# A change to a kernel

A Trainium2 kernel in raw Bass. Each change is traced through the code before it is run; then its result is given, and at the end why.

## The reference

~~~python
import numpy as np
import jax
import jax.numpy as jnp
def _softmax(x, axis=-1):
    return jax.nn.softmax(x, axis=axis)
def _gelu(x):
    return jax.nn.gelu(x, approximate=True)
def _silu(x):
    return jax.nn.silu(x)
def _sigmoid(x):
    return jax.nn.sigmoid(x)
def _layernorm(x, axis=-1, eps=1e-05):
    m = jnp.mean(x, axis=axis, keepdims=True)
    v = jnp.var(x, axis=axis, keepdims=True)
    return (x - m) / jnp.sqrt(v + eps)
def _scatter_add(tgt, idx, src, axis=0):
    return tgt.at[idx].add(src)
def _segment_sum(src, seg, n):
    return jax.ops.segment_sum(src, seg, n)
kernel_name = 'mk_adj_preln_d1_adj_r2_eeea70'
def setup_inputs(seed: int=0):
    np.random.seed(seed)
    _w = jnp.asarray
    def _rec_inputs():
        import jax
        import jax.numpy as jnp
        _gk = jax.random.key(seed)
        x = -0.0005207 + 1.001 * jax.random.normal(jax.random.fold_in(_gk, 1), (4096, 128), jnp.float32)
        _a = jax.random.bernoulli(jax.random.fold_in(_gk, 2), 0.00195312, (4096, 4096))
        adj = _a.astype(jnp.int32)
        return (x, adj)
    x, adj = _rec_inputs()
    def _L0_gnn_setup():
        import jax, jax.numpy as jnp
        import numpy as np
        ALPHA = 0.2
        MASK_VAL = -9000000000000000.0
        key = jax.random.key(seed)
        k1, k2, k3, k4 = jax.random.split(key, 4)
        N, Fin, Fout = (4096, 128, 128)
        h = jax.random.normal(k1, (N, Fin), dtype=jnp.float32)
        adj = jax.random.randint(k2, (N, N), 0, 2, dtype=jnp.int32)
        W = jax.random.normal(k3, (Fin, Fout), dtype=jnp.float32) * 0.06
        a = jax.random.normal(k4, (2 * Fout, 1), dtype=jnp.float32) * 0.06
        return {'h': h, 'adj': adj, 'W': W, 'a': a}
    _L0_gnn_all = _L0_gnn_setup()
    _L0_gnn_in = {k: v for k, v in _L0_gnn_all.items() if k in ('W', 'a')}
    del _L0_gnn_all
    return {'x': x, 'adj': adj, 'L0_gnn_W': _L0_gnn_in['W'], 'L0_gnn_a': _L0_gnn_in['a']}
def reference(x, adj, L0_gnn_W, L0_gnn_a):
    import jax
    import jax.numpy as jnp
    def _L0_gnn_ref(h, adj, W, a):
        import jax, jax.numpy as jnp
        import numpy as np
        ALPHA = 0.2
        MASK_VAL = -9000000000000000.0
        Fout = W.shape[1]
        Wh = h @ W
        a1, a2 = (a[:Fout, 0], a[Fout:, 0])
        e = (Wh @ a1)[:, None] + (Wh @ a2)[None, :]
        e = jnp.where(e > 0, e, ALPHA * e)
        e = jnp.where(adj > 0, e, MASK_VAL)
        attention = jax.nn.softmax(e, axis=1)
        h_prime = attention @ Wh
        return jax.nn.elu(h_prime)
    h = jnp.maximum(_layernorm(x, axis=-1), 0.0)
    x = x + _L0_gnn_ref(h, adj, L0_gnn_W, L0_gnn_a)
    return x
_drawn_inputs = setup_inputs
def setup_inputs(seed=0):
    import zlib
    import numpy as np
    out = dict(_drawn_inputs(seed))
    spreads = {}
    factors = {}
    for name, (base, spread) in spreads.items():
        noise = np.random.default_rng([zlib.crc32(name.encode()), seed]).standard_normal(out[name].shape)
        drawn = base * np.exp(spread * noise) if base else spread * noise
        out[name] = jnp.asarray(drawn.astype(out[name].dtype))
    for name, factor in factors.items():
        out[name] = (out[name] * factor).astype(out[name].dtype)
    return out
~~~

## The kernel

This version passes the check below. Parts that the changes do not touch are left out, as marked.

~~~python
from contextlib import ExitStack
import math
import concourse.bass as bass
from concourse import mybir
ALU = mybir.AluOpType
ACT = mybir.ActivationFunctionType
AX = mybir.AxisListType
F32 = mybir.dt.float32
F16 = mybir.dt.float16
BF16 = mybir.dt.bfloat16
I32 = mybir.dt.int32
U32 = mybir.dt.uint32
U8 = mybir.dt.uint8
P = 128
BT = 4
BLOCK = BT * P
CT = 2 * BT
CHUNK = CT * P
EPS = 1e-5
ALPHA = 0.2
B = 1.0 - ALPHA
LOG_WEIGHT = 7.5 * math.log(2.0)
LOG_VALUE = 10.0 * math.log(2.0)
SEED = 2.0 ** -50
WEIGHT_RANGE = (0.6, 60000.0)
VALUE_SQUARES = 60000.0 ** 2
VALUE_RMS = 4.0
MASKED = 9e15
RING = 4
QUARTER = 32
WORDS = 4
PT = 3
def bass_graph_attention(nc: bass.Bass, x: bass.AP, adj: bass.AP, w: bass.AP, a: bass.AP, out: bass.AP):
    N, F = x.shape
    T = N // P
    NB = N // BLOCK
    G = NB // 2
    C = N // CHUNK
    U = NB
    NA = U + U // 2
    LOADS = [*range(U)] + [n for i in range(4) for n in (U + i, NA + i)] + [*range(NA + 4, C * U)]
    AT = [LOADS.index(n) for n in range(C * U)]
    FILLED = [len([m for m in LOADS[:AT[n] + 1] if AT[m] % RING == AT[n] % RING and (m < NA) == (n < NA)]) for n in range(C * U)]
    V = F + 1
    W2 = F + 2
    VP = 160
    LO, HI = 0, 1
    BANKS = ((0, 3), (3, 6), (6, 8))
# ... lines 49 to 53 left out
    x_lin = x.rearrange("(c p t) f -> c p (t f)", p=P, t=CT)
    out_lin = out.rearrange("(c p t) f -> c p (t f)", p=P, t=CT)
    adj_set = adj.rearrange("(c h r t) (s k j) -> c s h k r t j", h=4, r=QUARTER, t=CT, k=4, j=BLOCK)
    adj_rows_v = adj.rearrange("(b p q) j -> b p q j", p=P, q=BT)
    out_rows_v = out.rearrange("(b p q) f -> b p q f", p=P, q=BT)
    with ExitStack() as ctx:
        def sb(name, shape, dt):
            return ctx.enter_context(nc.sbuf_tensor(name, shape, dt))
        def ps(name, shape, dt):
            return ctx.enter_context(nc.psum_tensor(name, shape, dt))
        def sem(name):
            return ctx.enter_context(nc.semaphore(name))
# ... lines 66 to 74 left out
        val = sb("val", [P, T, 2, VP], F16)
        val_flat = val[:].rearrange("p t e v -> p (t e v)")
        val_word = val_flat.bitcast(F32).rearrange("p (t e v) -> p t e v", t=T, e=2)
        wh_sb = sb("wh_sb", [P, T, W2], F32)
        second = sb("second", [P, 4 * CHUNK], F32)
        h_t = second[:, 0:2 * CHUNK].rearrange("p (b i) -> p b i", b=4)
        v32 = second[:, 2 * CHUNK:4 * CHUNK].rearrange("p (g t f) -> p g t f", g=2, t=CT)
        num = sb("num", [P, CT, V], F32)
        hp = sb("hp", [P, CT, F], F32)
        neg = sb("neg", [P, CT, F], F32)
        pos = v32[:, 0]
        w_sb = sb("w_sb", [P, W2], F32)
        wa_t = sb("wa_t", [P, W2], F32)
        a_sb = sb("a_sb", [2, F], F32)
        ident = sb("ident", [P, P], F32)
        ident_b = sb("ident_b", [P, P], BF16)
        log_weight = sb("log_weight", [P, 1], F32)
        log_value = sb("log_value", [P, 1], F32)
        step_bias = sb("step_bias", [P, 1], F32)
        warm = sb("warm", [P, 1], F32)
        stats = sb("stats", [P, T, 6], F32)
        twice = sb("twice", [P, T], F32)
        apart = sb("apart", [P, T], F32)
        spread_sq = sb("spread_sq", [P, T], F32)
        var4 = sb("var4", [P, T], F32)
        half_rstd = sb("half_rstd", [P, T], F32)
        minus_half = sb("minus_half", [P, CT], F32)
        gq = sb("gq", [P, 2, T], F32)
        gq_hi = sb("gq_hi", [P, 2, T], F32)
        gq_word = sb("gq_word", [P, 2, T], F32)
        dv = sb("dv", [P, T], F32)
        seed_row = sb("seed_row", [P, V], F32)
        rz = sb("rz", [P, CT], F32)
        ones = sb("ones", [P, 1], F32)
        squares = sb("squares", [P, G], F32)
        in_range = sb("in_range", [P, 2 * T + G], F32)
        above_low = sb("above_low", [P, 2 * T], F32)
        check = sb("check", [P, 2], F32)
        outside = sb("outside", [1, 2], F32)
        general = sb("general", [1, 1], I32)
        slot = [raw[:, s].rearrange("p t j -> p (t j)") for s in range(RING)]
        adj_rows = slot[1]
        score = slot[2].bitcast(F32)
        keep = slot[3].bitcast(F32)
        weights_t = keep.rearrange("p (t i) -> p t i", i=P)
        f2_row = g_row[:]
        row_max = sb("row_max", [P, 2], F32)
        row_sum = sb("row_sum", [P, 2], F32)
        x_tile, res_tile, hp_tile, pos_tile, neg_tile = hn[:, 0, 0], hn[:, 0, 1], hn[:, 0, 2], hn[:, 0, 3], hn[:, 1, 0]
        acc = ps("acc", [P, 4, 512], F32)
        mask_t = ps("mask_t", [P, 2, 2, 512], F32)
        aux = acc[:, 3, :]
        words_h = words[:].bitcast(F16).rearrange("p s (i e) -> p s i e", e=2)
        gq_word_h = gq_word[:].bitcast(F16).rearrange("p u (t e) -> p u t e", e=2)
        mask_pairs = mask[:].bitcast(BF16).rearrange("p s t (j h) -> p s t j h", h=2)
        maskt_pairs = mask_t[:].bitcast(BF16)
        maskt_quads = mask_t[:].rearrange("p s h x -> p s (h x)").bitcast(U32)
        maskt_fourths = mask_t[:].rearrange("p s h x -> p s (h x)").bitcast(U8).rearrange("p s (i e) -> p s e i", e=4)
        set_bytes = [second[:].bitcast(U8).rearrange("p (h t j) -> p h t j", h=RING, t=CT), mask]
        set_quads = [second[:].bitcast(U32), mask[:].rearrange("p h t j -> p (h t j)").bitcast(U32)]
        maskt_bytes = mask_t[:].bitcast(U8).rearrange("p s h (i e) -> p s h i e", e=2)
        def acc_tile(t):
            return acc[:, t // PT, (t % PT) * V:(t % PT + 1) * V]
        def acc_bank(k):
            t0, t1 = BANKS[k]
            return acc[:, k, 0:(t1 - t0) * V].rearrange("p (t v) -> p t v", v=V)
        def projected(bank, n):
            return bank[:, 0:n * W2].rearrange("p (t f) -> p t f", f=W2)
        def group(g):
            return slice(g * CT, (g + 1) * CT)
        def turned_bank(b):
            return mask_t[:, 1, b % 2, :]
        def rows_of(c):
            t0 = T * VP // 2 + c % 2 * CHUNK
            return val_flat.bitcast(F32)[:, t0:t0 + CHUNK].rearrange("p (t f) -> p t f", f=F)
        x_in = [sem(f"x_in{b}") for b in range(NB)]
        w_in = sem("w_in")
        raw_in = [[sem(f"raw_in{s}_{k}") for k in range(2)] for s in range(RING)]
        set_in = [sem(f"set_in{h}") for h in range(RING)]
        set_turned = sem("set_turned")
        pad_clear = sem("pad_clear")
        pad_ready = sem("pad_ready")
        val_moved = [sem(f"val_moved{k}") for k in range(2)]
        rows_in = [sem(f"rows_in{c}") for c in range(C)]
        first_bytes = sem("first_bytes")
        act_bytes = sem("act_bytes")
        turned = sem("turned")
        words_ready = sem("words_ready")
        words_free = sem("words_free")
        acc_done = sem("acc_done")
        acc_free = sem("acc_free")
        ident_ready = sem("ident_ready")
        consts = sem("consts")
        warm_ready = sem("warm_ready")
        dve_chain = sem("dve_chain")
        mean_in = sem("mean_in")
        var_ready = sem("var_ready")
        rstd_ready = sem("rstd_ready")
        hn_dve = sem("hn_dve")
        hn_act = sem("hn_act")
        hn_pool = sem("hn_pool")
        wt_ps = sem("wt_ps")
        wt_ready = sem("wt_ready")
        wa_ps = sem("wa_ps")
        wa_ready = sem("wa_ready")
        ht_ps = sem("ht_ps")
        ht_ready = sem("ht_ready")
        wh_ps = sem("wh_ps")
        wh_ready = sem("wh_ready")
        exps_ready = sem("exps_ready")
        word_ready = sem("word_ready")
        v32_first = sem("v32_first")
        v32_ready = sem("v32_ready")
        vh_ready = sem("vh_ready")
        vl_first = sem("vl_first")
        vl_ready = sem("vl_ready")
        z_ready = sem("z_ready")
        spread_ps = sem("spread_ps")
        grow_ready = sem("grow_ready")
        wh_sum = sem("wh_sum")
        mean_ps = sem("mean_ps")
        mean_ready = sem("mean_ready")
        rz_ready = sem("rz_ready")
        hp_ready = sem("hp_ready")
        neg_ready = sem("neg_ready")
        pos_ready = sem("pos_ready")
        ex_ready = sem("ex_ready")
        sum_ready = sem("sum_ready")
        res_ready = sem("res_ready")
        less_one = sem("less_one")
        last_rz = sem("last_rz")
        last_pos = sem("last_pos")
        last_ex = sem("last_ex")
        last_res = sem("last_res")
        out_done = sem("out_done")
        squares_ready = sem("squares_ready")
        check_ready = sem("check_ready")
        check_ps = sem("check_ps")
        act_done = sem("act_done")
        pool_done = sem("pool_done")
        general_ready = sem("general_ready")
        gen_spread = sem("gen_spread")
        gen_row = sem("gen_row")
        gen_in = sem("gen_in")
        gen_step = sem("gen_step")
        gen_max = sem("gen_max")
        gen_exp = sem("gen_exp")
        gen_turned = sem("gen_turned")
        gen_copied = sem("gen_copied")
        gen_prod = sem("gen_prod")
        gen_neg = sem("gen_neg")
        gen_elu = sem("gen_elu")
        gen_res = sem("gen_res")
        gen_out = sem("gen_out")
        GEN_STEPS = 10
        OUT_DMAS = C - 1 + 3
        SP_QUARTERS, ACT_QUARTERS = (0, 1), (2, 3)
        block = ctx.enter_context(nc.Block())
        def wait_bank(engine, c, k):
            if k < 2:
                engine.wait_ge(acc_done, 2 * c + k + 1)
            else:
                engine.wait_ge(words_free, U * BT * (c + 1))
        @block.sync
        def _(sp):
            def load_x(b):
                sp.dma_start(x_sb[:, b * BT:(b + 1) * BT, :], x_v[b]).then_inc(x_in[b], 16)
            def load_raw(n, k):
                rows = adj_v[0, k, n] if n < U else adj_lin[n // U, n % U][:, k * BT:(k + 1) * BT]
                i = AT[n] % RING
                sp.dma_start(raw[:, i, k * BT:(k + 1) * BT], rows).then_inc(raw_in[i][k], 16)
            def load_set(n):
                i = AT[n] % RING
                for k in SP_QUARTERS:
                    sp.dma_start(raw[k * QUARTER:(k + 1) * QUARTER, i], adj_set[n // U, n % U // 4, n % 4, k]).then_inc(set_in[i], 16)
            def move_values(b):
                k = b // 4
                sp.dma_start(val_set[b % 4 * QUARTER:(b % 4 + 1) * QUARTER, 16 * k:16 * k + 16].rearrange("p (l q) e v -> p l (q e v)", l=4),
                             val[:, b * BT:(b + 1) * BT].rearrange("p q e v -> p (q e v)")).then_inc(val_moved[k], 16)
            def load_rows(c):
                if c == 0:
                    sp.dma_start(rows_of(c).rearrange("p (b q) f -> p b (q f)", b=2), x_v[0:2].rearrange("b p q f -> p b (q f)")).then_inc(rows_in[c], 16)
                else:
                    sp.dma_start(rows_of(c).rearrange("p t f -> p (t f)"), x_lin[c]).then_inc(rows_in[c], 16)
            for b in range(4):
                load_x(b)
            load_raw(0, 0)
            for b in range(4, 6):
                load_x(b)
            load_raw(0, 1)
            for b in range(6, NB):
                load_x(b)
            for at in range(1, C * U):
                n = LOADS[at]
                if n >= NA:
                    sp.wait_ge(act_bytes, 2 * (at - RING) + 1)
                    load_set(n)
                else:
                    for k in range(2):
                        if (at, k) == (RING, 0):
                            sp.wait_ge(first_bytes, 1)
                        elif at >= RING:
                            sp.wait_ge(act_bytes, 2 * (at - RING) + (k if LOADS[at - RING] < NA else 1))
                        load_raw(n, k)
                if at == U + 1:
                    sp.wait_ge(vl_first, 2)
                    sp.wait_ge(vl_ready, G - 1)
                    sp.wait_ge(pad_ready, 2)
                    sp.wait_ge(ht_ps, NB)
                    for b in range(4, NB):
                        move_values(b)
                if at == U + 3:
                    for b in range(4):
                        move_values(b)
                if at == U + 4:
                    sp.wait_ge(words_free, 6 * BT)
                    sp.wait_ge(val_moved[1], 4 * 16)
                    load_rows(0)
                if at == 2 * U:
                    sp.wait_ge(words_free, U * BT)
                    load_rows(1)
                if at == 22:
                    sp.wait_ge(out_done, 16)
                    load_rows(2)
            sp.wait_ge(out_done, 2 * 16)
            load_rows(C - 1)
            last = out_lin[C - 1].rearrange("p (t f) -> p t f", f=F)
            for k, (t0, t1) in enumerate(BANKS):
                sp.wait_ge(last_res, k + 1)
                sp.dma_start(last[:, t0:t1], rows_of(C - 1)[:, t0:t1]).then_inc(out_done, 16)
            sp.wait_ge(general_ready, 1)
            with sp.If(sp.value_load(general[0:1, 0:1], min_val=0, max_val=1) > 0):
                sp.wait_ge(out_done, 16 * OUT_DMAS)
                with sp.Fori(0, NB) as b:
                    with sp.Fori(0, BT) as q:
                        sp.wait_ge(gen_res, b * BT + q + 1)
                        sp.nop(nofuse=True)
                        sp.dma_start(adj_rows, adj_rows_v[bass.ds(b, 1), :, bass.ds(q, 1)].rearrange("g p q j -> (g p q) j")
                                     ).then_inc(gen_in, 16)
                        sp.dma_start(x_tile, x_v[bass.ds(b, 1), :, bass.ds(q, 1)].rearrange("g p q f -> (g p q) f")
                                     ).then_inc(gen_in, 16)
                        sp.wait_ge(gen_res, b * BT + q + 2)
                        sp.nop(nofuse=True)
                        sp.dma_start(out_rows_v[bass.ds(b, 1), :, bass.ds(q, 1)].rearrange("g p q f -> (g p q) f"), res_tile
                                     ).then_inc(gen_out, 16)
                        sp.wait_ge(gen_out, (b * BT + q + 1) * 16)
                        sp.nop(nofuse=True)
            sp.wait_ge(out_done, 16 * OUT_DMAS)
        @block.gpsimd
        def _(pool):
            nc.gpsimd.memset(ident[:], 0.0).then_inc(ident_ready, 1)
            pool.wait_ge(ident_ready, 1)
            nc.gpsimd.affine_select(out=ident[:], in_=ident[:], compare_op=ALU.not_equal, fill=1.0, base=0,
                                    pattern=[[-1, P]], channel_multiplier=1).then_inc(ident_ready, 1)
            pool.wait_ge(ident_ready, 2)
            nc.gpsimd.tensor_copy(ident_b[:], ident[:]).then_inc(ident_ready, 1)
            nc.gpsimd.memset(ones[:], 1.0)
            nc.gpsimd.memset(seed_row[:], SEED).then_inc(consts, 1)
            nc.gpsimd.memset(val_word[:, :, :, V // 2:VP // 2], 0.0).then_inc(pad_clear, 1)
            pool.sem_inc(hp_ready, 1)
            def inverse_deviation(i, t0, t1):
                pool.wait_ge(var_ready, i + 1)
                nc.gpsimd.tensor_tensor(half_rstd[:, t0:t1], var4[:, t0:t1], minus_half[:, 0:t1 - t0], ALU.pow).then_inc(rstd_ready, 1)
            def centre(b):
                pool.wait_ge(mean_in, b // 2 + 2)
                pool.wait_ge(ht_ps, b - 1)
                for q in range(2, BT):
                    t = b * BT + q
                    last = nc.gpsimd.tensor_scalar(hn[:, b % 2, q], x_sb[:, t], -2.0, twice[:, t:t + 1], ALU.mult, ALU.add)
                last.then_inc(hn_pool, 1)
            def weigh(g):
                pool.wait_ge(z_ready, 2)
                if g == 2:
                    pool.wait_ge(vl_first, 2)
                if g == 3:
                    pool.wait_ge(vl_ready, 1)
                nc.gpsimd.tensor_tensor(v32[:, g % 2], wh_sb[:, group(g), 0:F],
                                        dv[:, group(g)].unsqueeze(2).broadcast_to([P, CT, F]), ALU.mult).then_inc(v32_ready, 1)
                pool.wait_ge(vh_ready, g + 2)
                nc.gpsimd.tensor_tensor(val[:, group(g), 1, 0:F], v32[:, g % 2], val[:, group(g), 0, 0:F], ALU.subtract
                                        ).then_inc(vl_ready, 1)
            inverse_deviation(0, 0, BT)
            inverse_deviation(1, BT, CT)
            for g in range(1, G):
                centre(2 * g)
                centre(2 * g + 1)
                inverse_deviation(g + 1, g * CT, (g + 1) * CT)
            for g in range(1, G):
                weigh(g)
            total = hp
            nc.gpsimd.tensor_tensor(total[:], wh_sb[:, group(0), 0:F], wh_sb[:, group(1), 0:F], ALU.add).then_inc(wh_sum, 1)
            for g in range(2, G):
                pool.wait_ge(wh_sum, g - 1)
                nc.gpsimd.tensor_tensor(total[:], total[:], wh_sb[:, group(g), 0:F], ALU.add).then_inc(wh_sum, 1)
            for i, n in enumerate((4, 2, 1)):
                pool.wait_ge(wh_sum, G - 1 + i)
                nc.gpsimd.tensor_tensor(total[:, 0:n], total[:, 0:n], total[:, n:2 * n], ALU.add).then_inc(wh_sum, 1)
            def tail(c):
                pool.wait_ge(rz_ready, c + 1)
                nc.gpsimd.tensor_tensor(hp[:], num[:, :, 0:F], rz[:].unsqueeze(2).broadcast_to([P, CT, F]), ALU.mult
                                        ).then_inc(hp_ready, 1)
                pool.wait_ge(hp_ready, c + 2)
                pool.nop(nofuse=True)
                nc.gpsimd.tensor_scalar(neg[:], hp[:], 0.0, None, ALU.min).then_inc(neg_ready, 1)
                pool.wait_ge(pos_ready, c + 1)
                pool.wait_ge(rows_in[c], 16)
                nc.gpsimd.tensor_tensor(hp[:], hp[:], rows_of(c), ALU.add).then_inc(sum_ready, 1)
                pool.wait_ge(res_ready, c + 1)
            pool.wait_ge(squares_ready, G)
            pool.wait_ge(mean_ps, 1)
            for c in range(C - 1):
                tail(c)
            pool.wait_ge(rows_in[C - 1], 16)
            nc.gpsimd.tensor_scalar(hp[:], rows_of(C - 1), -1.0, None, ALU.add).then_inc(less_one, 1)
            pool.drain().then_inc(pool_done, 1)
        @block.scalar
        def _(act):
            act.dma_start(w_sb[:, 0:F], w).then_inc(w_in, 16)
            act.dma_start(a_sb[:], a.rearrange("(k o) e -> k (o e)", k=2)).then_inc(w_in, 16)
            act.wait_ge(consts, 6)
            nc.scalar.activation(warm[:], warm[:], ACT.Exp).then_inc(warm_ready, 1)
            def centre(b):
                act.wait_ge(mean_in, b + 1 if b < 2 else b // 2 + 2)
                if b >= 2:
                    act.wait_ge(ht_ps, b - 1)
                for q in range(2) if b >= 2 else range(2, BT):
                    t = b * BT + q
                    last = nc.scalar.activation(hn[:, b % 2, q], x_sb[:, t], ACT.Identity, scale=-2.0, bias=twice[:, t:t + 1])
                last.then_inc(hn_act, 1)
            def rectify(b):
                act.wait_ge(ht_ps, b + 1)
                if b >= 4:
                    act.wait_ge(wh_ps, 3 * (b // 2 - 2) + 3)
                nc.scalar.activation(h_t[:, b % 4], turned_bank(b), ACT.Relu, scale=-1.0).then_inc(ht_ready, 1)
            def exponentials(g0, g1):
                act.wait_ge(wh_ready, 3 * g1)
                tt = slice(g0 * CT, g1 * CT)
                f1, f2 = (wh_sb[:, tt, F + u] for u in range(2))
                for row, f, scale, bias in ((gq[:, 0, tt], f1, -B, log_weight), (gq[:, 1, tt], f2, B, log_weight),
                                            (dv[:, tt], f2, ALPHA, log_value)):
                    nc.scalar.activation(row, f, ACT.Exp, scale=scale, bias=bias[:, 0:1]).then_inc(exps_ready, 1)
            def high_values(g, t0, t1):
                if g == 0:
                    act.wait_ge(v32_first, t1 // BT)
                else:
                    act.wait_ge(v32_ready, g)
                nc.scalar.copy(val[:, g * CT + t0:g * CT + t1, 0, 0:F], v32[:, g % 2, t0:t1]).then_inc(vh_ready, 1)
            def to_bytes(c, u, k):
                n = c * U + u
                i = AT[n] % RING
                act.wait_ge(raw_in[i][k], FILLED[n] * 16)
                if n >= RING:
                    act.wait_ge(turned, n - RING + 1)
                nc.scalar.activation(mask[:, u % RING, k * BT:(k + 1) * BT], raw[:, i, k * BT:(k + 1) * BT], ACT.Sign,
                                     scale=1.0, bias=step_bias[:, 0:1]).then_inc(act_bytes, 1)
            def set_to_bytes(n):
                i, h, slot_in = (n - NA) // 4, n % 4, AT[n] % RING
                act.wait_ge(set_in[slot_in], 64 * FILLED[n])
                if i == 0:
                    act.wait_ge(vl_ready, G - 1)
                    act.wait_ge(wh_ps, 3 * G)
                elif i == 1:
                    act.wait_ge(turned, U + h + 1)
                else:
                    act.wait_ge(set_turned, 4 * (i - 1))
                for k in range(2):
                    nc.scalar.activation(set_bytes[i % 2][:, h, k * BT:(k + 1) * BT], raw[:, slot_in, k * BT:(k + 1) * BT], ACT.Sign,
                                         scale=1.0, bias=step_bias[:, 0:1]).then_inc(act_bytes, 1)
            def load_set(at):
                if at >= C * U or LOADS[at] < NA:
                    return
                n, i = LOADS[at], at % RING
                act.wait_ge(act_bytes, 2 * (at - RING) + 1)
                for k in ACT_QUARTERS:
                    act.dma_start(raw[k * QUARTER:(k + 1) * QUARTER, i], adj_set[n // U, n % U // 4, n % 4, k]).then_inc(set_in[i], 16)
            def row_copy(g, k):
                act.wait_ge(spread_ps, 2 * g + k + 1)
                if g == 0:
                    nc.scalar.copy(g_row[:, k * 512:(k + 1) * 512], mask_t[:, 0, k, :]).then_inc(grow_ready, 1)
                else:
                    nc.scalar.copy(g_row[:, g * CHUNK:(g + 1) * CHUNK].rearrange("p (l q k h) -> p k l q h", l=2, q=BT, k=2)[:, k],
                                   aux.rearrange("p (q h l) -> p l q h", q=BT, l=2)).then_inc(grow_ready, 1)
            def square(g):
                if g >= 1:
                    act.wait_ge(squares_ready, g)
                nc.scalar.activation(neg[:], val[:, group(g), 0, 0:F], ACT.Square, accum_out=squares[:, g:g + 1]
                                     ).then_inc(squares_ready, 1)
            centre(0)
            centre(1)
            act.wait_ge(wt_ps, 1)
            nc.scalar.copy(wa_t[:], aux[:, 0:W2]).then_inc(wt_ready, 1)
            rectify(0)
            act.wait_ge(wa_ps, 1)
            nc.scalar.copy(w_sb[:, F:W2], aux[:, F:W2]).then_inc(wa_ready, 1)
            rectify(1)
            centre(2)
            centre(3)
            exponentials(0, 1)
            rectify(2)
            rectify(3)
            row_copy(0, 0)
            row_copy(0, 1)
            high_values(0, 0, BT)
            to_bytes(0, 0, 1)
            centre(4)
            centre(5)
            rectify(4)
            rectify(5)
            high_values(0, BT, CT)
            centre(6)
            centre(7)
            to_bytes(0, 1, 0)
            rectify(6)
            rectify(7)
            to_bytes(0, 1, 1)
            exponentials(1, G)
            to_bytes(0, 2, 0)
            to_bytes(0, 2, 1)
            high_values(1, 0, CT)
            to_bytes(0, 3, 0)
            high_values(2, 0, CT)
            to_bytes(0, 3, 1)
            high_values(3, 0, CT)
            for i in range(2 * (G - 1)):
                row_copy(1 + i // 2, i % 2)
                to_bytes(0, 4 + i // 2, i % 2)
            load_set(U + 1)
            to_bytes(0, 7, 0)
            to_bytes(0, 7, 1)
            act.wait_ge(vh_ready, 2 + G - 1)
            for g in range(G):
                square(g)
            def tail(c):
                act.wait_ge(neg_ready, c + 1)
                nc.scalar.activation(hp[:], hp[:], ACT.Relu).then_inc(pos_ready, 1)
                nc.scalar.activation(neg[:], neg[:], ACT.Exp).then_inc(ex_ready, 1)
            def store(c):
                act.wait_ge(res_ready, c + 1)
                if c == 0:
                    act.dma_start(out_v[c].rearrange("p b q f -> p b (q f)"),
                                  rows_of(c).rearrange("p (b q) f -> p b (q f)", b=2)).then_inc(out_done, 16)
                else:
                    act.dma_start(out_lin[c], rows_of(c).rearrange("p t f -> p (t f)")).then_inc(out_done, 16)
            for at in range(U, C * U):
                n = LOADS[at]
                if n < NA:
                    for k in range(2):
                        to_bytes(1, n % U, k)
                else:
                    set_to_bytes(n)
                load_set(at - 1 + RING)
                if at == 14:
                    tail(0)
                if at == 16:
                    store(0)
                if at == 23:
                    tail(1)
                if at == 27:
                    store(1)
            tail(2)
            store(2)
            nc.scalar.activation(warm[:], warm[:], ACT.Exp).then_inc(warm_ready, 1)
            act.drain().then_inc(act_done, 1)
            for k, (t0, t1) in enumerate(BANKS):
                act.wait_ge(last_rz, k + 1)
                if k < 2:
                    for t in range(t0, t1):
                        last = nc.scalar.activation(pos[:, t], num[:, t, 0:F], ACT.Relu, scale=rz[:, t:t + 1])
                    last.then_inc(last_pos, 1)
                for t in range(t0, t1):
                    last = nc.scalar.activation(neg[:, t], num[:, t, 0:F], ACT.Exp, scale=rz[:, t:t + 1])
                last.then_inc(last_ex, 1)
            act.wait_ge(general_ready, 1)
            with act.If(act.value_load(general[0:1, 0:1], min_val=0, max_val=1) > 0):
                act.sem_inc(gen_row, 1)
                with act.Fori(0, T) as t:
                    act.wait_ge(gen_spread, t + 1)
                    nc.scalar.copy(f2_row[:, bass.ds(t * P, P)], acc[:, 1, 0:P]).then_inc(gen_row, 1)
                with act.Fori(0, T) as t:
                    act.wait_ge(gen_max, t + 1)
                    nc.scalar.activation(score, score, ACT.Exp, bias=row_max[:, 1:2], accum_out=row_sum[:, 0:1]
                                         ).then_inc(gen_exp, 1)
                    act.wait_ge(gen_neg, t + 1)
                    nc.scalar.activation(neg_tile, neg_tile, ACT.Exp).then_inc(gen_elu, 1)
        @block.vector
        def _(dve):
            links = [0]
            def link(ins):
                links[0] += 1
                ins.then_inc(dve_chain, 1)
                dve.wait_ge(dve_chain, links[0])
            nc.vector.memset(log_weight[:], LOG_WEIGHT).then_inc(consts, 1)
            nc.vector.memset(log_value[:], LOG_VALUE).then_inc(consts, 1)
            nc.vector.memset(step_bias[:], -0.5).then_inc(consts, 1)
            nc.vector.memset(warm[:], 0.0).then_inc(consts, 1)
            nc.vector.memset(minus_half[:], -0.5).then_inc(consts, 1)
            def row_halves(b):
                dve.wait_ge(x_in[b], 16)
                for t in range(b * BT, (b + 1) * BT):
                    last = nc.vector.bn_stats(stats[:, t, :], x_sb[:, t, :])
                return last
            def moments(i, t0, t1):
                tt = slice(t0, t1)
                nc.vector.tensor_tensor(twice[:, tt], stats[:, tt, 1], stats[:, tt, 4], ALU.add).then_inc(mean_in, 1)
                link(nc.vector.tensor_tensor(apart[:, tt], stats[:, tt, 1], stats[:, tt, 4], ALU.subtract))
                nc.vector.scalar_tensor_tensor(spread_sq[:, tt], stats[:, tt, 2], F * EPS, stats[:, tt, 5], ALU.add, ALU.add)
                link(nc.vector.tensor_tensor(apart[:, tt], apart[:, tt], apart[:, tt], ALU.mult))
                nc.vector.scalar_tensor_tensor(var4[:, tt], spread_sq[:, tt], 4.0 / F, apart[:, tt], ALU.mult, ALU.add
                                               ).then_inc(var_ready, 1)
            def centre(b):
                dve.wait_ge(mean_in, b + 1)
                for q in range(2):
                    t = b * BT + q
                    last = nc.vector.tensor_scalar(hn[:, b % 2, q], x_sb[:, t], -2.0, twice[:, t:t + 1], ALU.mult, ALU.add)
                last.then_inc(hn_dve, 1)
            def keep_projected(g, k):
                t0, t1 = BANKS[k]
                tt = slice(g * CT + t0, g * CT + t1)
                dve.wait_ge(wh_ps, 3 * g + k + 1)
                dve.wait_ge(rstd_ready, g + 2 if g else 1 + (t1 > BT))
                nc.vector.tensor_tensor(wh_sb[:, tt], projected(acc[:, k, :], t1 - t0),
                                        half_rstd[:, tt].unsqueeze(2).broadcast_to([P, t1 - t0, W2]), ALU.mult).then_inc(wh_ready, 1)
            def make_words(g0, g1, exps):
                tt = slice(g0 * CT, g1 * CT)
                dve.wait_ge(exps_ready, exps - 1)
                link(nc.vector.tensor_scalar(gq_hi[:, :, tt].bitcast(U32), gq[:, :, tt].bitcast(U32), 0xFFFFE000, None,
                                             ALU.bitwise_and))
                nc.vector.tensor_copy(gq_word_h[:, :, tt, HI], gq_hi[:, :, tt]).then_inc(word_ready, 1)
                nc.vector.tensor_tensor(gq_word_h[:, :, tt, LO], gq[:, :, tt], gq_hi[:, :, tt], ALU.subtract).then_inc(word_ready, 1)
            def split_weights_sums(g0, g1, exps):
                tt = slice(g0 * CT, g1 * CT)
                dve.wait_ge(exps_ready, exps)
                dve.wait_ge(pad_clear, 1)
                link(nc.vector.tensor_copy(val[:, tt, 0, F], dv[:, tt]))
                nc.vector.tensor_tensor(val[:, tt, 1, F], dv[:, tt], val[:, tt, 0, F], ALU.subtract).then_inc(z_ready, 1)
                dve.wait_ge(word_ready, 4 if g0 else 2)
                nc.vector.tensor_copy(val_word[:, tt, 0, V // 2 + 1], gq_word[:, 1, tt]).then_inc(pad_ready, 1)
            def first_values(k):
                tt = slice(k * BT, (k + 1) * BT)
                dve.wait_ge(exps_ready, 3)
                nc.vector.tensor_tensor(v32[:, 0, tt], wh_sb[:, tt, 0:F], dv[:, tt].unsqueeze(2).broadcast_to([P, BT, F]), ALU.mult
                                        ).then_inc(v32_first, 1)
            def first_low_values(k):
                tt = slice(k * BT, (k + 1) * BT)
                dve.wait_ge(vh_ready, k + 1)
                nc.vector.tensor_tensor(val[:, tt, 1, 0:F], v32[:, 0, tt], val[:, tt, 0, 0:F], ALU.subtract).then_inc(vl_first, 1)
            def turn_set(n):
                i, m = (n - NA) // 4, n % 4
                if m == 0:
                    dve.wait_ge(act_bytes, 2 * AT[n + 3] + 1)
                dve.wait_ge(words_ready, 4 * (n - 1))
                nc.vector.transpose(maskt_quads[:, n % 2].rearrange("p (t h r) -> p t h r", h=4, r=QUARTER),
                                    set_quads[i % 2].rearrange("p (h t j m) -> p m t h j", h=4, t=CT, m=4)[:, m]).then_inc(set_turned, 1)
            def weights(c, u, q):
                n = c * U + u
                if q == 0:
                    if n < NA:
                        dve.wait_ge(turned, n + 1)
                    else:
                        dve.wait_ge(set_turned, n - NA + 1)
                        if n in (NA, 2 * U):
                            dve.wait_ge(val_moved[u // 4], 4 * 16)
                if n >= 1:
                    dve.wait_ge(words_free, 4 * n + q - WORDS + 1)
                t = u * BT + q
                if n < NA:
                    word, bytes_t = gq_word[:, 1, t:t + 1], maskt_bytes[:, u % 2, q // 2, :, q % 2]
                else:
                    word, bytes_t = word_set[:, t, 0, V // 2 + 1:V // 2 + 2], maskt_fourths[:, u % 2, q]
                nc.vector.scalar_tensor_tensor(words[:, q], g_row[:, c * CHUNK:(c + 1) * CHUNK], word, bytes_t, ALU.max, ALU.mult
                                               ).then_inc(words_ready, 1)
            def take_sums(c):
                dve.wait_ge(hp_ready, c + 1)
                for k, (t0, t1) in enumerate(BANKS):
                    wait_bank(dve, c, k)
                    nc.vector.tensor_tensor(num[:, t0:t1], acc_bank(k), seed_row[:].unsqueeze(1).broadcast_to([P, t1 - t0, V]), ALU.add
                                            ).then_inc(acc_free, 1)
                dve.wait_ge(acc_free, 3 * c + 3)
                nc.vector.reciprocal(rz[:], num[:, :, F]).then_inc(rz_ready, 1)
            def result(c):
                dve.wait_ge(ex_ready, c + 1)
                dve.wait_ge(sum_ready, c + 1)
                nc.vector.scalar_tensor_tensor(rows_of(c), neg[:], -1.0, hp[:], ALU.add, ALU.add
                                               ).then_inc(res_ready, 1)
            for b in range(2):
# ... lines 660 to 704 left out
            for c in range(1, C):
                dve.wait_ge(grow_ready, 2 * c + 2)
                for u in range(U):
                    for q in range(BT):
# ... lines 709 to 712 left out
                        if (u, q) == (0, 2):
                            take_sums(c - 1)
                        if (u, q) == ((3, 2) if c == 1 else (4, 3)):
                            result(c - 1)
            dve.wait_ge(squares_ready, G)
            W = 2 * T
# ... lines 719 to 724 left out
            def last_result(k):
                t0, t1 = BANKS[k]
                dve.wait_ge(last_ex, k + 1)
                nc.vector.scalar_tensor_tensor(rows_of(C - 1)[:, t0:t1], neg[:, t0:t1], 1.0, hp[:, t0:t1], ALU.min, ALU.add
                                               ).then_inc(last_res, 1)
            dve.wait_ge(less_one, 1)
# ... lines 731 to 757 left out
                    def then(ins):
                        step[0] += 1
                        ins.then_inc(gen_step, 1)
                        dve.wait_ge(gen_step, t * GEN_STEPS + step[0])
# ... lines 762 to 787 left out
        def _(pe):
            pe.wait_ge(ident_ready, 3)
            pe.wait_ge(consts, 6)
            def turn_x(b):
                pe.wait_ge(hn_act, b + 1)
                if b < 2:
                    pe.wait_ge(hn_dve, b + 1)
                else:
                    pe.wait_ge(hn_pool, b - 1)
                    pe.wait_ge(ht_ready, b - 1)
                for q in range(BT):
                    last = nc.tensor.transpose(turned_bank(b)[:, q * P:(q + 1) * P], hn[:, b % 2, q], ident[:])
                last.then_inc(ht_ps, 1)
            def project(g, k):
                t0, t1 = BANKS[k]
                pe.wait_ge(ht_ready, 2 * g + 1 + (t1 > BT))
                if g >= 1:
                    pe.wait_ge(wh_ready, 3 * (g - 1) + k + 1)
                bank = projected(acc[:, k, :], PT)
                for t in range(t0, t1):
                    last = nc.tensor.matmul(bank[:, t - t0], h_t[:, (2 * g + t // BT) % 4, (t % BT) * P:(t % BT + 1) * P], w_sb[:],
                                            start=True, stop=True)
                last.then_inc(wh_ps, 1)
            def spread_words(g, k):
                pe.wait_ge(word_ready, 4 if g else 2)
                bank = mask_t[:, 0, k, :] if g == 0 else aux
                for q in range(BT):
                    t = g * CT + k * BT + q
                    last = nc.tensor.transpose(bank[:, q * P:(q + 1) * P], gq_word[:, 0, t:t + 1].broadcast_to([P, P]), ident[:])
                last.then_inc(spread_ps, 1)
            def turn(c, u):
                n = c * U + u
                pe.wait_ge(act_bytes, 2 * AT[n] + 1)
                if n >= 2:
                    pe.wait_ge(words_ready, 4 * (n - 1))
                for h in range(2):
                    for t in range(CT):
                        last = nc.tensor.transpose(maskt_pairs[:, u % 2, h, t * P:(t + 1) * P], mask_pairs[:, u % RING, t, :, h], ident_b[:])
                last.then_inc(turned, 1)
            def product(c, u, q):
# ... lines 828 to 831 left out
                if n in (NA, 2 * U) and q == 0:
                    pe.wait_ge(val_moved[u // 4], 4 * 16)
                v = val if n < NA else val_set
                for t in range(CT):
                    if first and t % PT == 0:
                        if c == 0:
                            pe.wait_ge(wh_ready, 3 * (G - 1) + t // PT + 1)
                        else:
                            pe.wait_ge(acc_free, 3 * (c - 1) + t // PT + 1)
                    high = words_h[:, q, t * P:(t + 1) * P, HI]
# ... lines 842 to 862 left out
            def keep_awake(n):
                for _ in range(n):
                    nc.tensor.matmul(mask_t[:, 0, 0, :], ident_b[:], ident_b[:].unsqueeze(1).broadcast_to([P, BT, P]), start=True, stop=True)
# ... lines 866 to 923 left out
            for c in range(1, C):
                for u in range(U):
                    if (c, u) == (C - 1, U - 1):
                        last_product()
                    else:
                        if c * U + u + 1 < NA:
                            turn(c, u + 1)
# ... lines 931 to 954 left out
_INS = ['x', 'adj', 'L0_gnn_W', 'L0_gnn_a']
_OUTS = [((4096, 128), 'float32')]
def kernel(**inputs):
# ... lines 958 to 963 left out
    for name in _INS:
        a = _np.ascontiguousarray(inputs[name])
        arrays[f"in_{name}_dram"] = a
        args.append(nc.dram_tensor(f"in_{name}_dram", a.shape, _mybir.dt.from_np(a.dtype), kind="ExternalInput").ap())
    for i, (shape, dtype) in enumerate(_OUTS):
        dt = _mybir.dt.from_np(_np.dtype(dtype))
        args.append(nc.dram_tensor(f"out_{i}_dram", shape, dt, kind="ExternalOutput").ap())
# ... lines 971 to 975 left out
~~~

## The check

Each version is built for the chip and then run in the instruction-level simulator with its race detector on. The run must end, and the outputs must be finite and agree with the reference within bounds. A version can fail by a data race, a semaphore race, a deadlock, NaN or inf, wrong values, a read of memory that it has not written, or a refusal by the build. The simulator fills memory that was never written with NaN and refuses most reads of bytes that still belong to an earlier tile.

## Change 1, to the kernel above

~~~diff
--- before.py
+++ after.py
@@ -228,7 +228,7 @@
         gen_out = sem("gen_out")
         GEN_STEPS = 10
         OUT_DMAS = C - 1 + 3
-        SP_QUARTERS, ACT_QUARTERS = (0, 1), (2, 3)
+        SP_QUARTERS, ACT_QUARTERS = (0, 2, 1, 3), ()
         block = ctx.enter_context(nc.Block())
         def wait_bank(engine, c, k):
             if k < 2:
~~~

### Trace

1. The diff has one hunk. `SP_QUARTERS, ACT_QUARTERS` goes from `(0, 1), (2, 3)` to `(0, 2, 1, 3), ()`. It touches the two `load_set` functions, the ring `raw[:, i]`, the source view `adj_set`, and the semaphores `set_in[i]` and `act_bytes`. No shape, tile or PSUM bank changes.

2. Constants. N=4096, T=32, NB=8, G=4, C=4, U=8, NA=12. LOADS = 0..7, 8, 12, 9, 13, 10, 14, 11, 15, 16..31. Set loads (n≥12) sit at at=9, 11, 13, 15, then 16..31. The slot is at % 4.

3. Does every partition quarter still get written? SP's `load_set(n)` loops `for k in SP_QUARTERS` into `raw[k * QUARTER:(k + 1) * QUARTER, i]` from `adj_set[n // U, n % U // 4, n % 4, k]`. With k = 0, 2, 1, 3 this covers partitions 0-31, 64-95, 32-63 and 96-127, each once. ACT's version used `n, i = LOADS[at], at % RING`, and SP uses `i = AT[n] % RING` with n = LOADS[at], so AT[n] = at. The slot, source and destination are identical. A plain int32 copy is legal from the SP queue.

4. Did ACT and SP cover the same set of positions? ACT calls `load_set(U + 1)` (at=9) and then `load_set(at - 1 + RING)` for at=8..31, that is 11..34, returning for ≥32 or n<12. This gives 9, 11, 13, 15, 16..31. SP's loop `for at in range(1, C * U)` with `n >= NA` gives the same list, so the coverage is complete.

5. Counts on `set_in`. The reader waits with `act.wait_ge(set_in[slot_in], 64 * FILLED[n])`.
- n=12: at=9, slot 1, FILLED=1, waits for 64.
- n=14: at=13, slot 1, FILLED=2, waits for 128.
- n=16: at=16, slot 0, FILLED=1, waits for 64.
- n=31: slot 3 holds at=11, 15, 19, 23, 27, 31, so FILLED=6 and the wait is for 384.
Each load still posts 4×16=64, now all from SP. The totals match.

6. Can increments of a later load meet an earlier wait? The Trainium skill, "DMA: Bandwidth & Descriptors", warns that two DMAs in flight on one semaphore can fill each other's count, and that completion is not FIFO per issuing engine. Each wait here asks for the full sum of the four quarters. The next set load into slot 1 (at=13) is issued only after `sp.wait_ge(act_bytes, 2 * (at - RING) + 1)` = 19. That value is produced by the activations of `set_to_bytes(12)`, which follow ACT's wait for 64. No later increment can arrive before that wait has passed.

7. Is the overwrite of the slot ordered after both reads of its previous content? The value 2(at−4)+1 looks one short of two increments per load, so the increments need counting. ACT's listing starts at `to_bytes(0, 0, 1)`; half (0,0,0) signals `first_bytes` instead, as `sp.wait_ge(first_bytes, 1)` shows. After position j is fully converted, `act_bytes` = 2j+1, since ACT converts in LOADS order and only ACT's activations increment it.
- at=9 waits for 11, position 5 done, slot 1.
- at=16 waits for 25, position 12 done, slot 0.
- at=31 waits for 55, position 27 done, slot 3.
Both halves `raw[:, i, k*BT:(k+1)*BT]` read all 128 partitions, so the wait covers quarters 2 and 3 as well. It is the same expression that guarded them on ACT.

8. Did the moved DMAs lean on any other ACT-side ordering? `raw` slots 1-3 alias `adj_rows`, `score` and `keep` of the general path. Each set load is waited on by `set_to_bytes` before ACT's `If`, and SP's general DMAs come after `general_ready`. The allocation of `raw` lies in lines left out; the bytes written are unchanged.

9. ACT's `load_set` now holds only `act.wait_ge(act_bytes, 2 * (at - RING) + 1)`. At `load_set(U + 1)` it needs 11, and `to_bytes(0, 6, 1)` has been issued, reaching 13. In the loop, `load_set(at + 3)` needs 2(at−1)+1 after position at was issued. These waits are met by ACT's own earlier activations and remain in place; no wait disappears with the empty loop.

10. Can a deadlock arise from SP's blocking waits (`vl_ready`, `words_free`, `out_done` at at=22)? `set_in` reached 64·FILLED only after SP's quarters 0 and 1 were issued at the same program point, so every consumer already depended on SP reaching `load_set(n)`. The two added DMAs carry no wait of their own and stand directly beside those quarters. At at=22, `out_done` ≥16 needs `store(0)`, issued after ACT's position 16, whose load SP issued earlier. The dependency graph gains no new edge that could close a cycle.

11. Neighbours. On SP the four DMAs write disjoint partitions, so their completion order does not matter. `move_values` and `load_rows` follow later, with their waits unchanged. On ACT the stores keep `res_ready`. `kernel`, `product` and `last_product` are partly left out and nothing here rests on them.

12. Weighing. The change moves two DMA issues per set load from ACT to SP, with the same bytes and the same totals. The riskiest new access is SP's write to partitions 64-127 of a reused slot, closed by `sp.wait_ge(act_bytes, 2 * (at - RING) + 1)`, and its read is closed by `act.wait_ge(set_in[slot_in], 64 * FILLED[n])`. The version is expected to pass.

Verdict before the run: it passes the check (chance of passing: 95 in 100).

### Result

The version failed with a semaphore race.

~~~text
SemaphoreRace: Activation (I-678) increments semaphore 180:out_done from 32 to 48 and is not ordered after SP (I-220)'s wait for it >= 32, which can be met by Activation (I-656) (incremented it to 32) and also by this update: on hardware the wait may pass after either.
~~~

## Trying a fix

SP's `sp.wait_ge(out_done, 2 * 16)` before `load_rows(C - 1)` counts `store(0)` and `store(1)`. I-656 is `store(1)`, and I-678 is `store(2)`, raising 32 to 48; its `res_ready` wait proves neither SP's wait nor `store(1)`'s completion. Before the change, `load_set(31)`, called at `at == 28`, put ACT DMAs behind `store(1)`. Their strongly ordered increments of `set_in[3]`, awaited by `set_to_bytes(31)`, placed `store(2)` after those counted increments. The empty `ACT_QUARTERS` removed that link. A repair must order `store(2)` after `store(1)`'s full completion; an ACT wait for 32 supplies it and keeps all quarters on SP. `store(1)` needs none: position 23, loaded after SP's wait for 16, is awaited before it.

~~~diff
--- before.py
+++ after.py
@@ -533,4 +533,5 @@
                     store(1)
             tail(2)
+            act.wait_ge(out_done, 2 * 16)
             store(2)
             nc.scalar.activation(warm[:], warm[:], ACT.Exp).then_inc(warm_ready, 1)
~~~

ACT now issues I-678's store only after both counted stores have finished, so its increment follows everything SP's wait for 32 counted. SP's three last stores follow SP's own wait for the same 32, so they should not race with the new ACT wait. `store(0)` and `store(1)` depend on nothing later, so no cycle arises, and the final total stays 96. The remaining risk is another ordering that the removed ACT loads carried. Chance of passing: 90 in 100.

The patched version passed the check.

The run confirms that ordering `store(2)` after both counted stores removes the race and that the check finds no second fault; the patched version was not run on a chip. The patch cures the fault and keeps all four quarters on SP. It gives up any overlap of `store(1)` and `store(2)`, which the kernel before the change did not have either. The text of the try says that a repair must order `store(2)` after `store(1)`'s full completion, which is too strict. Ordering `store(2)` after SP's wait for 32, or giving it a semaphore that this wait does not read, would also remove this race.

## Why change 1 failed

The rule that decides the case: an increment that a wait did not count is safe when it is ordered after the wait, or after the increments that the wait counted. Before the change the second held, through ACT's two quarters of load 31.

The Trainium skill, "DMA: Bandwidth & Descriptors", says that a DMA's semaphore increment lands only after that engine's earlier writes. A 32-partition quarter uses all 16 engines, so the full count on `set_in[3]` covered `store(1)`. That the checker credits this order is inferred, not printed.

A chip could be harmed (not run). The same page says a later DMA's early engines can fill a shared count, and `load_rows(C - 1)` would then overwrite `rows_of(1)` while `store(1)` still reads it.

The trace in hindsight. No step visited `sp.wait_ge(out_done, 2 * 16)`. Step 10 looked only at the wait for 16, and only for deadlock.

Step 11 dismissed the place with "On ACT the stores keep `res_ready`". That wait orders a store after DVE's `result`, not after the previous store's completion.

Step 8 asked whether "the moved DMAs lean on any other ACT-side ordering", but not what leaned on them. Step 9's "no wait disappears" is true of the lines, yet the `set_in` wait stopped covering ACT's queue.

Step 12 named SP's write to partitions 64-127 as the riskiest access, but the danger lay in the order that ACT's queue lost. Step 6 cited the shared-semaphore warning and applied it to `set_in` alone. Listing ACT's DMAs in issue order (`store(1)`, load 31, `store(2)`) against SP's waits at 16 and 32 would have shown the gap. The counts in steps 2 to 7 and 9 recount correctly.

To carry over. When DMAs are moved off a queue, list the DMAs that remain on it. For each partial wait on a semaphore they share, check what still orders the later DMA's increment after the wait or after the increments that the wait counts.
